# A change to a kernel

A Trainium2 kernel in raw Bass. Each change is traced through the code before it is run; then its result is given, and at the end why.

## The inputs

From the reference program:

~~~python
kernel_name = 'mk_xattn_ffn_d1_seqx_r8_f1d4cc'
~~~

The reference program's inputs, by name, type and shape:

~~~text
x: float32 [16, 64, 512]
ctx_4096: float32 [16, 64, 512]
fside_Bx32xSxS2_0: float32 [16, 32, 64, 64]
mask_BxSxS2_bk0: bool [16, 64, 64]
L0_xattn_Wq: float32 [512, 4096]
L0_xattn_Wk: float32 [512, 4096]
L0_xattn_Wv: float32 [512, 4096]
L0_xattn_Wo: float32 [4096, 512]
L0_ffn_base_W: float32 [512, 512]
L0_ffn_base_b: float32 [512]
L0_ffn_router_W: float32 [15, 512]
L0_ffn_router_b: float32 [15]
L0_ffn_A: float32 [8, 16, 512]
L0_ffn_B: float32 [8, 512, 16]
L0_ffn_expert_map: int32 [15]
~~~

## The kernel

This version passes the check below. Parts that the changes do not touch are left out, as marked.

~~~python
from contextlib import ExitStack
import concourse.bass as bass
from concourse import mybir
F32 = mybir.dt.float32
F32R = mybir.dt.float32r
U32 = mybir.dt.uint32
U8 = mybir.dt.uint8
I32 = mybir.dt.int32
ALU = mybir.AluOpType
ACT = mybir.ActivationFunctionType
AX = mybir.AxisListType
P = 128
B, S, D, H, DH = 16, 64, 512, 32, 128
T = B * S
NT = T // P
DC = D // P
HALF = T // 2
NB = B // 2
NP = H // 2
E, R, NR = 8, 16, 15
ER = E * R
ARW = 256
SCALE = float(DH) ** -0.5
LORA_SCALE = 2.0
EPS = 1e-5
NEG = -1e30
SLOT = {1: 0, 2: 1, 6: 2, 7: 3, 5: 4, 3: 5, 4: 6}
PROD = {k: p for p, k in SLOT.items()}
TW = {2: 1, 3: 0, 4: 2, 6: 3}
RAW = {0: (0, 0), 1: (1, 0), 5: (1, 1)}
NV, NK, NQ = 16, 16, 16
NBLK = NV + NK + NQ
NSET = 4 + NK + NQ
Q0 = NV + NK - 1
QA = NV + NK
def is_q(n):
    return n == Q0 or n > QA
def block_of_q(m):
    return QA + m if m else Q0
def wset(n):
    return n // 4 if n < NV else n - 12
def last_of(w):
    return 4 * w + 3 if w < 4 else w + 12
def tokens_of(n):
    return n if n < 4 else (n + 1) % 4
ORDER = [(1, 1), (0, 2), (1, 2), (0, 4), (0, 3), (0, 7), (1, 6), (1, 7), (2, 1), (2, 2), (1, 5), (1, 3), (2, 6),
# ... lines 47 to 52 left out
DONE = {step: i + 1 for i, step in enumerate(ORDER)}
FIRST_TURN = [0, 1, 4, 6, 10, 12, 14, 16]
SECOND_TURN = [2, 3, 5, 7, 11, 13, 15, 17]
AGAIN = (8, 9)
NTURN = 18
SUM_ORDER = [1, 2, 3, 0, 4, 5, 6, 7]
NFW = DC + DC // 2 + 1
NX = 4
NRB = NT // 2
RB = 11
BASE = 16512
def xattn_ffn(nc, x, ctx_in, bias_in, mask_in, Wq, Wk, Wv, Wo, base_W, base_b, router_W, router_b,
# ... lines 65 to 77 left out
    v_hbm = nc.dram_tensor("v_hbm", (H // 4, NT, P, 4 * DH), F32).ap()
    k_hbm = nc.dram_tensor("k_hbm", (H, P, T), F32).ap()
    with ExitStack() as stack:
        def at(name, offset, shape, dt=F32):
            return nc.alloc_sbuf_tensor_at(name, shape, dt, offset=BASE + offset)
        def bank(name):
            return stack.enter_context(nc.psum_tensor(name, [P, 512], F32))
        def sem(name):
            return stack.enter_context(nc.semaphore(name))
# ... lines 87 to 121 left out
        ar = [at("ar_hi", R2, [P, DC, ARW], F32R), at("ar_lo", R2 + 4096, [P, DC, ARW], F32R)]
# ... lines 123 to 131 left out
        pT = [at("pT0", R4 + 12288, [P, NT, S]), at("pT1", R4 + 6144, [P, NT, S])]
# ... lines 133 to 136 left out
        b12 = [at("b12_hi", R4 + 16384, [P, 2, HALF], F32R), at("b12_lo", R4 + 20480, [P, 2, HALF], F32R)]
# ... lines 138 to 177 left out
        pG = [pP[0], pP[1], pO[0], pO[1]]
# ... lines 179 to 182 left out
        pO_of = [pO, [pT_, pS]]
        def x_bank(n):
            return pP[0] if n > QA else (pP[0], pY[0])[n % 2]
        def y_bank(n):
            return pP[1] if n > QA else (pP[1], pY[1])[n % 2]
        def first_turn(j):
            return (pS, pO[0])[j % 2]
        def second_turn(j):
            return (pT_, pO[1])[j % 2]
# ... lines 192 to 210 left out
        b12_h, b12_l, a21_h, a21_l = sem("b12_h"), sem("b12_l"), sem("a21_h"), sem("a21_l")
# ... lines 212 to 220 left out
        o_full, o_hi, o_lo = sem("o_full"), sem("o_hi"), sem("o_lo")
# ... lines 222 to 228 left out
        def ffn_weight(n, part):
            src = pW[n]
            if n < DC // 2:
                c = 2 * n
                return (ar[part][:, c:c + 2, 0:ER + NR],
                        src[:, :].rearrange("p (c n) -> p c n", c=2)[:, :, 0:ER + NR])
            if n < NFW - 1:
                return fw[part][:, n - DC // 2, :], src[:, :]
            return bt[part][:, :], src[:, :]
        def of_parity(o, slot, i):
            return o[:, slot, :].rearrange("p (t i q) -> p t i q", i=2, q=S)[:, :, i, :]
        def raw_of(w):
            return (wv_raw, HALF) if w < 4 else (wk_raw[w % 2], DH)
        def raw_block(w, r, c):
            raw, width = raw_of(w)
            return raw[:, 2 * r:2 * r + 2, c * width:(c + 1) * width]
        def tw_of(w):
            return twv if w < 4 else twk
        def w_source(w, slot):
            return tw_of(w)[:, TW[slot], :, :] if slot in TW else raw_block(w, *RAW[slot])
        def w_part(w, part):
            return ((wv_hi, wv_lo) if w < 4 else (wk_hi, wk_lo))[part]
        def a_part(j, part):
            return ((co_hi, co_lo) if j < 4 else (xo_hi, xo_lo))[part]
        def tile_cols(j):
            return slice(j % 4 * P, (j % 4 + 1) * P)
        def piece(n, i):
            if is_q(n):
                return q[:, i % 2, i // 2 * HALF:(i // 2 + 1) * HALF]
            return stage[n % 2][i][:, :]
        def wait_piece(eng, n, i):
            if not is_q(n):
                if n >= 2:
                    eng.wait_ge(put[n % 2][i], 16 * (n // 2))
            elif n > QA:
                eng.wait_ge(s_full, 2 * (n - QA) - 1 + i % 2)
        def wait_raw(eng, w, *blocks):
            if w == 0:
                for r, c in blocks:
                    eng.wait_ge(ld_v0[r][c], 16)
            elif w < 4:
                eng.wait_ge(ld_wv, 16 * w)
            else:
                eng.wait_ge(ld_wk[w % 2], 16 * ((w - 4) // 2 + 1))
        def next_set(n):
            return wset(n + 1) if n + 1 < NBLK and wset(n + 1) != wset(n) else None
        def late_set(n):
            return wset(n) if n > 0 and wset(n - 1) != wset(n) else None
        def prep_at(n):
            if 18 <= n < 30 and n % 3 == 0:
                return 4 + (n - 18) // 3
            return None
        @block.sync
        def _(sp):
            def load_wv0(r, c):
                sp.dma_start(raw_block(0, r, c), wv_d[:, 2 * r:2 * r + 2, c * HALF:(c + 1) * HALF]
                             ).then_inc(ld_v0[r][c], 16)
            def load_ctx(t):
                sp.dma_start(ctx[:, t, :], ctx_d[:, t, :]).then_inc(ld_ctx[t], 16)
            def load_wv(w):
                sp.wait_ge(w_lo[5], w)
                sp.wait_ge(tw_made, 4 * w)
                sp.dma_start(wv_raw[:, :, :], wv_d[:, :, 2 * w * HALF:2 * (w + 1) * HALF]).then_inc(ld_wv, 16)
            def load_wk(w):
                if w >= 6:
                    sp.wait_ge(w_lo[5], w - 1)
                    sp.wait_ge(tw_made, 4 * (w - 1))
                n = w + 12
                src, m = (wq_d, max(n - QA, 0)) if is_q(n) else (wk_d, min(n - NV, NK - 1))
                sp.dma_start(wk_raw[w % 2][:, :, :], src[:, :, 2 * m * DH:2 * (m + 1) * DH]
                             ).then_inc(ld_wk[w % 2], 16)
            def load_bias(h):
                for f in range(2):
                    for i in range(2):
                        sp.dma_start(bias[h % 2][64 * f:64 * f + 64, i::2, :], bias_d[f, i, h]
                                     ).then_inc(ld_bias[h % 2], 16)
            def load_wo(i):
                sp.dma_start(wo_raw[:, :, :], wo_d[:, 2 * i:2 * i + 2, :]).then_inc(ld_wo, 16)
            def load_k(i):
                sp.dma_start(k[:, :, :], k_hbm[2 * i:2 * i + 2].rearrange("h p t -> p h t")).then_inc(ld_k, 16)
            def load_v(i):
                sp.dma_start(v[:, :, :], v_hbm[i // 2, :, :, i % 2 * 2 * DH:(i % 2 + 1) * 2 * DH]
                             .rearrange("t p n -> p t n")).then_inc(ld_v, 16)
            def store(n, i, made_):
                sp.wait_ge(made_, n + 1)
                if n < NV:
                    dst = v_hbm[n // 4 * 2 + i % 2, tokens_of(n) + 4 * (i // 2)]
                else:
                    dst = k_hbm[min(n - NV, NK - 1) * 2 + i % 2, :, i // 2 * HALF:(i // 2 + 1) * HALF]
                sp.dma_start(dst, stage[n % 2][i][:, :]).then_inc(put[n % 2][i], 16)
# ... lines 319 to 329 left out
            for n in range(QA):
                if n == Q0:
                    for i in range(4):
                        sp.wait_ge(put[1][i], 16 * (Q0 // 2))
                        sp.wait_ge(put[0][i], 16 * (NV // 2 + 1))
                    load_k(0)
                if 0 < n:
# ... lines 337 to 381 left out
            for i in range(NP - 1):
# ... lines 383 to 390 left out
                if i + 24 < NSET:
                    load_wk(i + 24)
                sp.wait_ge(o_full, 4 * (i + 1))
                load_v(i + 1)
                if i == NP - 4:
# ... lines 396 to 417 left out
            def rstd_of(n):
                pool.wait_ge(ve_made, n + 1)
                b = n % NX
                nc.gpsimd.tensor_tensor(rstd[:, b:b + 1], ve[:, b:b + 1], mhalf[:, :], ALU.pow).then_inc(rstd_made, 1)
# ... lines 422 to 441 left out
            def add_mask(h):
                pool.wait_ge(ld_bias[h % 2], 64 * (h // 2 + 1))
                b = bias[h % 2]
                nc.gpsimd.tensor_tensor(b[:, :, :], b[:, :, :], madd[:, :, :], ALU.add).then_inc(bias_made, 1)
# ... lines 446 to 473 left out
        def _(act):
            act.wait_ge(made0, 2)
            nc.scalar.activation(warm[:, :], mhalf[:, :], ACT.Exp).then_inc(warmed, 1)
            def copy_p1(n):
                act.wait_ge(prod, DONE[n, 1])
                if n >= 2:
                    act.wait_ge(c11_made, n)
                nc.scalar.copy(c1_s[:, :], x_bank(n)[:, :]).then_inc(c1_made, 1)
            def copy_u(n):
                act.wait_ge(prod, DONE[n, 6])
                if n >= 2:
                    act.wait_ge(c21_made, n - 1)
                nc.scalar.copy(u_s[n % 2][:, :], x_bank(n)[:, :]).then_inc(u_made, 1)
            def copy_v(n):
                act.wait_ge(prod, DONE[n, 5])
                if n >= 1:
                    act.wait_ge(c22_made, n)
                nc.scalar.copy(v_s[:, :], x_bank(n)[:, :]).then_inc(v_made, 1)
            def copy_c12(n):
                act.wait_ge(prod, DONE[n, 3])
                wait_piece(act, n, 1)
                nc.scalar.copy(piece(n, 1), x_bank(n)[:, :]).then_inc(c12_made, 1)
            def higher(w, slot):
                if w >= 1 and w != 4:
                    act.wait_ge(prod, DONE[last_of(w - 1), PROD[slot]])
                if slot in TW:
                    act.wait_ge(tw_made, 4 * w + 1 + TW[slot])
                else:
                    wait_raw(act, w, RAW[slot])
                nc.scalar.copy(w_part(w, 0)[:, slot, :, :], w_source(w, slot)).then_inc(w_hi[slot], 1)
            def first_high(j):
                act.wait_ge(turned, FIRST_TURN[j] + 1)
                nc.scalar.copy(a_part(j, 0)[:, 0:2, :, tile_cols(j)],
                               first_turn(j)[:, :].rearrange("p (k c t) -> p k c t", k=2, c=2)).then_inc(a01_hi, 1)
            def rows_out(j):
                act.wait_ge(turned, AGAIN[1] + 1 if j == 0 else SECOND_TURN[j] + 1)
                if j != 1:
                    act.wait_ge(sum_step, 4 * SUM_ORDER.index(j))
                nc.scalar.copy(low[j // 4][:, :, :], second_turn(j)[:, :].rearrange("p (c t) -> p c t", c=DC)
                               ).then_inc(low_made, 1)
            def last_high(j):
                cols = tile_cols(j)
                act.wait_ge(turned, SECOND_TURN[j] + 1)
                nc.scalar.copy(a_part(j, 0)[:, 6, :, cols],
                               second_turn(j)[:, 2 * P:4 * P].rearrange("p (c t) -> p c t", c=2)).then_inc(a6_hi, 1)
            def sums_high(j):
                act.wait_ge(sum_step, 4 * (SUM_ORDER.index(j) + 1))
                nc.scalar.copy(a_part(j, 0)[:, 2:6, :, tile_cols(j)], sums_a[j // 4][:, :, :, :]).then_inc(as_hi, 1)
            def piece_of_first(i, p, bank_, made_):
                act.wait_ge(prod, DONE[0, p])
                nc.scalar.copy(piece(0, i), bank_[:, :]).then_inc(made_, 1)
            first_high(0)
            higher(0, 0)
            first_high(1)
            higher(0, 1)
            last_high(0)
            act.wait_ge(turned, SECOND_TURN[0] + 1)
            nc.scalar.copy(a21[0][:, :, :], second_turn(0)[:, 0:2 * P].rearrange("p (c t) -> p c t", c=2)
                           ).then_inc(a21_h, 1)
            wait_raw(act, 0, (0, 1))
            nc.scalar.copy(b12[0][:, :, :], raw_block(0, 0, 1)).then_inc(b12_h, 1)
            rows_out(1)
            last_high(1)
            piece_of_first(0, 2, pP[0], c11_made)
            copy_p1(1)
            higher(0, 5)
            sums_high(1)
            piece_of_first(2, 4, pP[1], c21_made)
            higher(0, 3)
            piece_of_first(1, 3, pP[0], c12_made)
            higher(0, 2)
            piece_of_first(3, 7, pP[1], c22_made)
            first_high(2)
            copy_u(1)
            rows_out(2)
            last_high(2)
            higher(0, 4)
            copy_p1(2)
            sums_high(2)
            copy_v(1)
            higher(0, 6)
            copy_c12(1)
            copy_u(2)
            first_high(3)
            rows_out(3)
            last_high(3)
            copy_v(2)
            sums_high(3)
            for n in range(3, QA):
# ... lines 563 to 588 left out
                if w is not None:
                    higher(w, 4)
            def exp(h):
                act.wait_ge(sub_made, h + 1)
                nc.scalar.activation(pr[h % 2][:, :, :], pr[h % 2][:, :, :], ACT.Exp).then_inc(exp_made, 1)
            def turned_p(h):
                act.wait_ge(t_full, h + 1)
                if h >= 2:
                    act.wait_ge(o_full, 2 * (h - 1))
                nc.scalar.copy(pT[h % 2][:, :, :], pT_of[h % 2][:, :].rearrange("p (j q) -> p j q", q=64)
                               ).then_inc(t_made, 1)
            def o_high(h):
                i, s = h // 2, h % 2
                for n in range(2):
                    act.wait_ge(o_full, 2 * h + n + 1)
                    if s == 0 and n == 0 and i >= 1:
                        act.wait_ge(y_full, NT * i)
                    nc.scalar.copy(of_parity(oT[0], s, n), pO_of[s][n][:, :].rearrange("p (t q) -> p t q", q=S)
                                   ).then_inc(o_hi, 1)
            def wo_high(i):
                act.wait_ge(ld_wo, 16 * (i + 1))
                if i >= 2:
                    act.wait_ge(y_full, NT * (i - 1))
                nc.scalar.copy(wo[i % 2][0][:, :, :], wo_raw[:, :, :]).then_inc(wo_h, 1)
            def split_ffn(n):
                act.wait_ge(fw_full, n + 1)
                dst, src = ffn_weight(n, 0)
                if n == NFW - 1:
                    nc.scalar.mul(dst, src, LORA_SCALE).then_inc(fw_hi, 1)
                else:
                    nc.scalar.copy(dst, src).then_inc(fw_hi, 1)
            n, w, late = QA, next_set(QA), late_set(QA)
            copy_p1(n)
            higher(w, 0)
            copy_c12(n - 1)
            higher(late, 5)
            higher(w, 1)
            higher(late, 6)
            copy_u(n)
            higher(w, 2)
            exp(0)
            higher(w, 3)
            copy_v(n)
            higher(w, 4)
            copy_c12(n)
            higher(w, 5)
            exp(1)
            higher(w, 6)
            n, w = QA + 1, next_set(QA + 1)
            copy_p1(n)
            higher(w, 0)
            higher(w, 1)
            copy_u(n)
            higher(w, 2)
            higher(w, 3)
            wo_high(0)
            copy_v(n)
            higher(w, 4)
            copy_c12(n)
            higher(w, 5)
            higher(w, 6)
            def higher_of(w, slot):
                if w is not None:
                    higher(w, slot)
# ... lines 653 to 677 left out
            o_high(h)
            o_high(h + 1)
            exp(h + 2)
            split_ffn(0)
            split_ffn(1)
            exp(h + 3)
            split_ffn(2)
            split_ffn(3)
            wo_high(NP - 1)
            turned_p(h + 2)
            turned_p(h + 3)
            split_ffn(4)
            split_ffn(5)
            o_high(h + 2)
            o_high(h + 3)
            split_ffn(6)
            for i in range(NT + 1):
                if i < NT:
                    b = i % NX
                    act.wait_ge(shift_made, i + 1)
                    if i >= NX:
                        act.wait_ge(turned, NTURN + i - NX + 1)
                    nc.scalar.activation(xn2[:, b, :], y[:, i, :], ACT.Identity, scale=rstd[:, b:b + 1],
                                         bias=shift[:, b:b + 1]).then_inc(xn2_made, 1)
                if i >= 1:
                    t = i - 1
                    act.wait_ge(turned, NTURN + t + 1)
                    nc.scalar.copy(xT_hi[:, :, t * P:(t + 1) * P],
                                   pTurn[t % 2][:, :].rearrange("p (c t) -> p c t", c=DC)).then_inc(turned_hi, 1)
            for n in range(NT // NRB):
# ... lines 708 to 710 left out
            for t in range(NT):
                act.wait_ge(hwT_full, t + 1)
                nc.scalar.copy(hwT_hi[:, t % 2, :], pTurn[t % 2][:, 0:P]).then_inc(hwT_h, 1)
        @block.vector
        def _(dve):
            def lower(dst, src, hi, done):
                nc.vector.tensor_tensor(dst, src, hi.bitcast(F32), ALU.subtract).then_inc(done, 1)
            def lower_w(w, slot):
                dve.wait_ge(w_hi[slot], w + 1)
                lower(w_part(w, 1)[:, slot, :, :], w_source(w, slot), w_part(w, 0)[:, slot, :, :], w_lo[slot])
            def make_c11(n):
                dve.wait_ge(prod, DONE[n, 2])
                dve.wait_ge(c1_made, n)
                wait_piece(dve, n, 0)
                nc.vector.tensor_tensor(piece(n, 0), y_bank(n)[:, :], c1_s[:, :], ALU.add).then_inc(c11_made, 1)
            def make_c22(n):
                dve.wait_ge(prod, DONE[n, 7])
                dve.wait_ge(v_made, n)
                wait_piece(dve, n, 3)
                nc.vector.tensor_tensor(piece(n, 3), y_bank(n)[:, :], v_s[:, :], ALU.add).then_inc(c22_made, 1)
            def make_c21(n):
                dve.wait_ge(prod, DONE[n, 4])
                wait_piece(dve, n, 2)
                nc.vector.tensor_tensor(piece(n, 2), y_bank(n)[:, :], u_s[n % 2][:, :], ALU.add).then_inc(c21_made, 1)
            def first_low(j):
                cols = tile_cols(j)
                dve.wait_ge(a01_hi, j + 1)
                lower(a_part(j, 1)[:, 0:2, :, cols], first_turn(j)[:, :].rearrange("p (k c t) -> p k c t", k=2, c=2),
                      a_part(j, 0)[:, 0:2, :, cols], a01_lo)
            def last_low(j):
                cols = tile_cols(j)
                dve.wait_ge(a6_hi, j + 1)
                lower(a_part(j, 1)[:, 6, :, cols], second_turn(j)[:, 2 * P:4 * P].rearrange("p (c t) -> p c t", c=2),
                      a_part(j, 0)[:, 6, :, cols], a6_lo)
            def sums_of_a(j):
                low_, s, k = low[j // 4], sums_a[j // 4], SUM_ORDER.index(j)
                one = first_turn(j)[:, :].rearrange("p (k c t) -> p k c t", k=2, c=2)
                dve.wait_ge(low_made, k + 1)
                if k >= 1:
                    dve.wait_ge(as_lo, k)
                nc.vector.tensor_tensor(s[:, 2, :, :], low_[:, 0:2, :], low_[:, 2:4, :], ALU.add).then_inc(sum_step, 1)
                if j >= 3:
                    first_low(j)
                dve.wait_ge(sum_step, 4 * k + 1)
                nc.vector.tensor_tensor(s[:, 0, :, :], s[:, 2, :, :], one[:, 0, :, :], ALU.subtract
                                        ).then_inc(sum_step, 1)
                nc.vector.tensor_tensor(s[:, 1, :, :], one[:, 0, :, :], low_[:, 0:2, :], ALU.subtract
                                        ).then_inc(sum_step, 1)
                dve.wait_ge(sum_step, 4 * k + 2)
                nc.vector.tensor_tensor(s[:, 3, :, :], one[:, 1, :, :], s[:, 0, :, :], ALU.subtract
                                        ).then_inc(sum_step, 1)
                if j >= 1:
                    last_low(j)
            def sums_low(j):
                cols = tile_cols(j)
                dve.wait_ge(as_hi, SUM_ORDER.index(j) + 1)
                lower(a_part(j, 1)[:, 2:6, :, cols], sums_a[j // 4][:, :, :, :], a_part(j, 0)[:, 2:6, :, cols], as_lo)
            def sums(n, t):
                nc.vector.bn_stats(st[:, n % NX, :], y[:, t, :]).then_inc(ln_step, 1)
            def aggregate(n):
                nc.vector.bn_aggr(mv[:, n % NX, :], st[:, n % NX, :]).then_inc(ln_step, 1)
            def plus_eps(n):
                b = n % NX
                nc.vector.tensor_scalar(ve[:, b:b + 1], mv[:, b, 1:2], EPS, None, ALU.add
                                        ).then_inc(ve_made, 1)
            def moments(n):
                dve.wait_ge(ln_step, 2 * n + 1)
                aggregate(n)
            def add_eps(n):
                dve.wait_ge(ln_step, 2 * n + 2)
                plus_eps(n)
            def moments_of_x(n):
                for m, t in ((2 * n, n), (2 * n + 1, n + 4)):
                    dve.wait_ge(ld_x[t], 16)
                    sums(m, t)
                for m in (2 * n, 2 * n + 1):
                    dve.wait_ge(ln_step, 4 * n + m - 2 * n + 1)
                    aggregate(m)
                for m in (2 * n, 2 * n + 1):
                    dve.wait_ge(ln_step, 4 * n + m - 2 * n + 3)
                    plus_eps(m)
            def normalise(n):
                for m, t in ((2 * n, n), (2 * n + 1, n + 4)):
                    b = m % NX
                    dve.wait_ge(rstd_made, m + 1)
                    if m >= NX:
                        dve.wait_ge(turned, 10 + m - NX + 1)
                    nc.vector.tensor_scalar(xn[:, b, :], y[:, t, :], mv[:, b, 0:1], rstd[:, b:b + 1],
                                            ALU.subtract, ALU.mult).then_inc(xn_made, 1)
            def first_t3():
                for rc in ((0, 1), (1, 1)):
                    dve.wait_ge(ld_v0[rc[0]][rc[1]], 16)
                nc.vector.tensor_tensor(twv[:, 0, :, :], raw_block(0, 1, 1), raw_block(0, 0, 1), ALU.subtract
                                        ).then_inc(tw_made, 1)
            def first_t2():
                dve.wait_ge(tw_made, 1)
                nc.vector.tensor_tensor(twv[:, 1, :, :], twv[:, 0, :, :], raw_block(0, 0, 0), ALU.add
                                        ).then_inc(tw_made, 1)
            def first_t1():
                nc.vector.tensor_tensor(twv[:, 2, :, :], raw_block(0, 0, 1), raw_block(0, 0, 0), ALU.subtract
                                        ).then_inc(tw_made, 1)
            def first_t4():
                dve.wait_ge(tw_made, 2)
                nc.vector.tensor_tensor(twv[:, 3, :, :], raw_block(0, 1, 0), twv[:, 1, :, :], ALU.subtract
                                        ).then_inc(tw_made, 1)
            lower_w(0, 0)
            first_low(0)
            first_low(1)
            lower_w(0, 1)
            dve.wait_ge(a21_h, 1)
            last_low(0)
            lower(a21[1][:, :, :], second_turn(0)[:, 0:2 * P].rearrange("p (c t) -> p c t", c=2), a21[0][:, :, :],
                  a21_l)
            dve.wait_ge(b12_h, 1)
            lower(b12[1][:, :, :], raw_block(0, 0, 1), b12[0][:, :, :], b12_l)
            sums_of_a(1)
            lower_w(0, 5)
            sums_low(1)
            first_t3()
            first_t2()
            lower_w(0, 3)
            lower_w(0, 2)
            make_c11(1)
            first_low(2)
            first_t1()
            first_t4()
            lower_w(0, 4)
            sums_of_a(2)
            make_c11(2)
            sums_low(2)
            lower_w(0, 6)
            make_c22(1)
            sums_of_a(3)
            make_c21(1)
            make_c22(2)
            sums_low(3)
            for n in range(3, QA):
                w, late, j = next_set(n), late_set(n), prep_at(n)
                if w is not None:
                    lower_w(w, 0)
                if late is not None:
                    lower_w(late, 5)
                make_c11(n)
                if w is not None:
                    lower_w(w, 1)
                make_c21(n - 1)
                if late is not None:
                    lower_w(late, 6)
                if j is not None:
                    sums_of_a(j)
                if w is not None:
                    lower_w(w, 2)
# ... lines 863 to 879 left out
                if 17 <= n < 29 and n % 3 == 2:
                    normalise((n - 17) // 3)
            def split_ffn(n):
                dve.wait_ge(fw_hi, n + 1)
                dst, src = ffn_weight(n, 1)
                hi, _ = ffn_weight(n, 0)
                if n == NFW - 1:
                    nc.vector.scalar_tensor_tensor(out=dst, in0=src, scalar=LORA_SCALE, in1=hi.bitcast(F32),
                                                   op0=ALU.mult, op1=ALU.subtract).then_inc(fw_lo, 1)
                else:
                    lower(dst, src, hi, fw_lo)
            last_pair = NP - 1
            def add_tile(pair, t):
                if pair < 0:
                    return
                dve.wait_ge(y_full, pair * NT + (t + 1))
                src = pL[t % 4] if pair == last_pair else pY[t % 2]
                nc.vector.tensor_tensor(y[:, t, :], y[:, t, :], src[:, :], ALU.add).then_inc(y_added, 1)
            def biased(h):
                dve.wait_ge(s_full, h + 1)
                dve.wait_ge(bias_made, h + 1)
                if h >= 2:
                    dve.wait_ge(t_full, h - 1)
                nc.vector.scalar_tensor_tensor(out=pr[h % 2][:, :, :],
                                               in0=pY[h % 2][:, :].rearrange("p (b k) -> p b k", k=S),
                                               scalar=SCALE, in1=bias[h % 2][:, :, :], op0=ALU.mult,
                                               op1=ALU.add).then_inc(s_read, 1)
            def largest(h):
                dve.wait_ge(s_read, h + 1)
                nc.vector.tensor_reduce(mx[h % 2][:, :], pr[h % 2][:, :, :], AX.X, ALU.max).then_inc(sm_step, 1)
            def less_max(h):
                dve.wait_ge(sm_step, 8 * (h // 2) + h % 2 + 1)
                nc.vector.tensor_tensor(pr[h % 2][:, :, :], pr[h % 2][:, :, :],
                                        mx[h % 2][:, :].unsqueeze(2).to_broadcast([P, NB, S]),
                                        ALU.subtract).then_inc(sub_made, 1)
            def add_up(h):
                c = 8 * (h // 2) + 3 * (h % 2) + 2
                dve.wait_ge(exp_made, h + 1)
                nc.vector.tensor_reduce(sm[h % 2][:, :], pr[h % 2][:, :, :], AX.X, ALU.add).then_inc(sm_step, 1)
                dve.wait_ge(sm_step, c + 1)
                nc.vector.reciprocal(rs[h % 2][:, :], sm[h % 2][:, :]).then_inc(sm_step, 1)
                dve.wait_ge(sm_step, c + 2)
                nc.vector.tensor_tensor(rs[h % 2][:, :], rs[h % 2][:, :], some[:, :], ALU.mult).then_inc(sm_step, 1)
            def weights(h):
                dve.wait_ge(sm_step, 8 * (h // 2) + 3 * (h % 2) + 5)
                nc.vector.tensor_tensor(pr[h % 2][:, :, :], pr[h % 2][:, :, :],
                                        rs[h % 2][:, :].unsqueeze(2).to_broadcast([P, NB, S]),
                                        ALU.mult).then_inc(p_made, 1)
            def o_low(h, n):
                s = h % 2
                dve.wait_ge(o_hi, 2 * h + n + 1)
                lower(of_parity(oT[1], s, n), pO_of[s][n][:, :].rearrange("p (t q) -> p t q", q=S),
                      of_parity(oT[0], s, n), o_lo)
            def lower_wo(i):
                dve.wait_ge(wo_h, i + 1)
                hi, lo = wo[i % 2]
                lower(lo[:, :, :], wo_raw[:, :, :], hi[:, :, :], wo_l)
            def lower_of(w, slot):
                if w is not None:
                    lower_w(w, slot)
            n, w, late = QA, next_set(QA), late_set(QA)
            lower_w(w, 0)
            lower_w(late, 5)
            make_c11(n)
            lower_w(w, 1)
            make_c21(n - 1)
            lower_w(late, 6)
            biased(0)
            lower_w(w, 2)
            largest(0)
            biased(1)
            less_max(0)
            largest(1)
            lower_w(w, 3)
            less_max(1)
            make_c22(n)
            lower_w(w, 4)
            add_up(0)
            lower_w(w, 5)
            make_c21(n)
            n, w2 = QA + 1, next_set(QA + 1)
            weights(0)
            lower_w(w, 6)
            lower_w(w2, 0)
            make_c11(n)
            add_up(1)
            lower_w(w2, 1)
            weights(1)
            lower_w(w2, 2)
            lower_w(w2, 3)
            make_c22(n)
            lower_w(w2, 4)
            lower_wo(0)
# ... lines 973 to 1034 left out
            add_tile(i, 1)
            add_up(h + 2)
            add_tile(i, 2)
            weights(h + 2)
            add_tile(i, 3)
            add_up(h + 3)
            split_ffn(2)
            add_tile(i, 4)
            weights(h + 3)
            split_ffn(3)
            add_tile(i, 5)
            add_tile(i, 6)
            add_tile(i, 7)
            lower_wo(NP - 1)
            o_low(h + 2, 0)
            o_low(h + 2, 1)
            split_ffn(4)
            split_ffn(5)
            o_low(h + 3, 0)
            o_low(h + 3, 1)
            split_ffn(6)
            dve.wait_ge(sel_made, E)
            for part in range(2):
                ins = nc.vector.memset(ar[part][:, :, ER + NR:ARW].bitcast(U32), 0)
            ins.then_inc(sel_made, 1)
            def chain(ins, n):
                ins.then_inc(r_step, 1)
                dve.wait_ge(r_step, n + 1)
            def two(bank_):
                return bank_[:, :].rearrange("p (t n) -> p t n", t=2)
            def keep(k):
                n = k * RB
                tiles = slice(k * NRB, (k + 1) * NRB)
                dve.wait_ge(g_full, (k + 1) * NRB)
                for i in (2 * k, 2 * k + 1):
# ... lines 1070 to 1120 left out
            def lower_hw(t):
                dve.wait_ge(hwT_h, t + 1)
                lower(hwT_lo[:, t % 2, :], pTurn[t % 2][:, 0:P], hwT_hi[:, t % 2, :], hwT_l)
            def plus_bb(t):
                nc.vector.tensor_tensor(y[:, t, :], y[:, t, :], bb[:, :], ALU.add).then_inc(yb_made, 1)
# ... lines 1126 to 1142 left out
        def _(pe):
            def product(bank_, pairs, first=True, last=True, read_between=False):
                terms = [(a[i], b[j]) for a, b in pairs for i, j in ((0, 0), (1, 0), (0, 1))]
                for n, (a, b) in enumerate(terms):
                    mm = nc.tensor.matmul(bank_, a, b, start=first and n == 0, stop=last and n == len(terms) - 1,
                                          skip_group_check=read_between)
                return mm
            def of_slots(j, slot, w):
                cols, hi, lo = tile_cols(j), w_part(w, 0), w_part(w, 1)
                return [((co_hi[:, slot, c, cols], co_lo[:, slot, c, cols]), (hi[:, slot, c, :], lo[:, slot, c, :]))
                        for c in range(2)]
            def times(n, p):
                w, slot = wset(n), SLOT[p]
                pe.wait_ge(w_lo[slot], w + 1)
                if n < 4 or n in (7, Q0):
                    j = 7 if n == Q0 else n % 7
                    if 2 <= slot <= 5:
                        pe.wait_ge(as_lo, SUM_ORDER.index(j) + 1)
                    else:
                        pe.wait_ge(a6_lo if slot == 6 else a01_lo, j + 1)
                if p in (1, 2):
                    before = n - 1 if n > QA else n - 2
                    if n == 2:
                        pe.wait_ge(c12_made if p == 1 else c22_made, 1)
                    elif before >= 0:
                        pe.wait_ge(c12_made if p == 1 else c21_made, before + 1)
                else:
                    pe.wait_ge({6: c1_made, 7: c11_made, 5: u_made, 3: v_made, 4: c22_made}[p],
                               n + 1 if p in (7, 4) else n)
                hi, lo = w_part(w, 0), w_part(w, 1)
                if n < NV:
                    pairs = of_slots(tokens_of(n), slot, w)
                else:
                    ah, al = (xo_hi, xo_lo) if is_q(n) else (co_hi, co_lo)
                    pairs = [((hi[:, slot, c, :], lo[:, slot, c, :]), (ah[:, slot, c, :], al[:, slot, c, :]))
                             for c in range(2)]
                dst = (x_bank if p in (1, 6, 5, 3) else y_bank)(n)
                product(dst[:, :], pairs, first=p in (1, 2, 7), last=p in (2, 3, 4), read_between=True).then_inc(prod, 1)
            def turn(src, dst):
                for c in range(DC):
                    mm = nc.tensor.transpose(dst[:, c * P:(c + 1) * P], src[:, c * P:(c + 1) * P], ident[:, :])
                mm.then_inc(turned, 1)
            def turn_ctx(t, dst):
                pe.wait_ge(ld_ctx[t], 16)
                turn(ctx[:, t, :], dst)
            def turn_pair(j):
# ... lines 1189 to 1198 left out
                else:
# ... lines 1200 to 1202 left out
                    turn(xn[:, (m + 1) % NX, :], second_turn(j))
            def warm_up(count):
                for _ in range(count):
                    nc.tensor.transpose(pY[1][:, 0:P], ident[:, :], ident[:, :])
            pe.wait_ge(made, 1)
            cols0 = tile_cols(0)
            a21_b12 = [((a21[0][:, c, :], a21[1][:, c, :]), (b12[0][:, c, :], b12[1][:, c, :])) for c in range(2)]
            a11_b12 = [((co_hi[:, 0, c, cols0], co_lo[:, 0, c, cols0]), (b12[0][:, c, :], b12[1][:, c, :]))
                       for c in range(2)]
            a21_b11 = [((a21[0][:, c, :], a21[1][:, c, :]), (wv_hi[:, 0, c, :], wv_lo[:, 0, c, :])) for c in range(2)]
            a22_b21 = [((co_hi[:, 6, c, cols0], co_lo[:, 6, c, cols0]), (wv_hi[:, 1, c, :], wv_lo[:, 1, c, :]))
                       for c in range(2)]
            a12_b22 = [((co_hi[:, 1, c, cols0], co_lo[:, 1, c, cols0]), (wv_hi[:, 5, c, :], wv_lo[:, 5, c, :]))
                       for c in range(2)]
            a22_b22 = [((co_hi[:, 6, c, cols0], co_lo[:, 6, c, cols0]), (wv_hi[:, 5, c, :], wv_lo[:, 5, c, :]))
                       for c in range(2)]
            warm_up(8)
            turn_ctx(0, first_turn(0))
            warm_up(4)
            turn_ctx(1, first_turn(1))
            warm_up(8)
            pe.wait_ge(w_lo[0], 1)
            pe.wait_ge(a01_lo, 1)
            product(pP[0][:, :], of_slots(0, 0, 0), last=False)
            times(1, 1)
            turn_ctx(4, second_turn(0))
            pe.wait_ge(w_lo[1], 1)
            product(pP[0][:, :], of_slots(0, 1, 0), first=False).then_inc(prod, 1)
            times(1, 2)
            turn_ctx(5, second_turn(1))
            pe.wait_ge(a21_l, 1)
            product(pP[1][:, :], a21_b11, last=False)
            pe.wait_ge(a6_lo, 1)
            product(pP[1][:, :], a22_b21, first=False).then_inc(prod, 1)
            pe.wait_ge(c11_made, 1)
            pe.wait_ge(b12_l, 1)
            product(pP[0][:, :], a11_b12, last=False)
            pe.wait_ge(w_lo[5], 1)
            product(pP[0][:, :], a12_b22, first=False).then_inc(prod, 1)
            pe.wait_ge(c21_made, 1)
            product(pP[1][:, :], a21_b12, last=False)
            product(pP[1][:, :], a22_b22, first=False).then_inc(prod, 1)
            turn_pair(2)
            times(1, 6)
# ... lines 1247 to 1271 left out
            def scores(h):
                m, s = h // 2, h % 2
                n = block_of_q(m)
                if s == 0:
                    pe.wait_ge(ld_k, 16 * (m + 1))
                pe.wait_ge(c12_made if s else c11_made, n + 1)
                if m == 0:
                    pe.wait_ge(c21_made if s else c12_made, Q0 + 1)
                elif m == 1:
                    pe.wait_ge(s_read, s + 1)
                else:
                    pe.wait_ge(y_added, NT * (m - 1) - 1 + s)
                for blk in range(NB):
                    if blk == NB // 2:
                        pe.wait_ge(c22_made if s else c21_made, n + 1)
                    for half in range(2):
                        b = 4 * (blk // 2) + 2 * half + blk % 2
                        mm = nc.tensor.matmul(pY[s][64 * half:64 * half + 64, blk * S:(blk + 1) * S],
                                              q[:, s, b * S:(b + 1) * S], k[:, s, b * S:(b + 1) * S],
                                              start=True, stop=True)
                mm.then_inc(s_full, 1)
            def turn_p(h):
                pe.wait_ge(p_made, h + 1)
                if h >= 2:
                    pe.wait_ge(o_lo, 4 * (h // 2))
                for j in range(NB // 2):
                    mm = nc.tensor.transpose(pT_of[h % 2][:, j * P:(j + 1) * P],
                                             pr[h % 2][:, 2 * j:2 * j + 2, :].rearrange("p a k -> p (a k)"), ident[:, :])
                mm.then_inc(t_full, 1)
            def times_v(h):
                s = h % 2
                if s == 0:
                    pe.wait_ge(ld_v, 16 * (h // 2 + 1))
                    pe.wait_ge(t_made, h + 1)
                else:
                    pe.wait_ge(t_made, h + 1)
                for t in range(NT):
                    for d in range(2):
                        for i in range(2):
                            rows = slice(64 * i, 64 * i + 64)
                            mm = nc.tensor.matmul(pO_of[s][i][64 * d:64 * d + 64, t * S:(t + 1) * S],
                                                  v[rows, t, s * DH + 64 * d:s * DH + 64 * d + 64],
                                                  pT[s][rows, t, :], start=True, stop=True)
                            if t == NT - 1 and d == 1:
                                mm.then_inc(o_full, 1)
            def times_wo(pair, t, heads=(0, 1)):
                if pair < last_pair:
                    if t == 0:
                        pe.wait_ge(wo_l, pair + 1)
                        pe.wait_ge(o_lo, 4 * (pair + 1))
                    if t < 2:
                        pe.wait_ge(s_read, 2 * pair + 3 + t)
                    else:
                        pe.wait_ge(y_added, pair * NT + t - 1)
                dst = pL[t % 4] if pair == last_pair else pY[t % 2]
                cols = slice(t * P, (t + 1) * P)
                o, w = oT, wo[pair % 2]
                mm = product(dst[:, :], [((o[0][:, i, cols], o[1][:, i, cols]), (w[0][:, i, :], w[1][:, i, :]))
                                         for i in heads], first=heads[0] == 0, last=heads[-1] == 1)
                if heads[-1] == 1:
                    mm.then_inc(y_full, 1)
            def ffn_weights(n):
                dst = pW[n]
                if n == 0:
                    pe.wait_ge(ld_a, 32)
                    pe.wait_ge(c12_made, NBLK)
                    pe.wait_ge(c21_made, NBLK)
                elif n == DC // 2:
                    pe.wait_ge(ld_ffn, 16 * (1 + DC))
                if n >= 2:
                    pe.wait_ge(fw_lo, n - 1)
                if n < DC // 2:
                    for i in range(2):
                        c = 2 * n + i
                        nc.tensor.transpose(dst[:, i * ARW:i * ARW + ER], a_raw[:, c * P:(c + 1) * P],
                                            ident[:, :])
                        mm = nc.tensor.transpose(dst[:, i * ARW + ER:i * ARW + ER + NR],
                                                 r_raw[:, c * P:(c + 1) * P], ident[0:NR, 0:NR])
                elif n < NFW - 1:
                    d = n - DC // 2
                    for o in range(DC):
                        mm = nc.tensor.transpose(dst[:, o * P:(o + 1) * P], bw_raw[:, o, d * P:(d + 1) * P],
                                                 ident[:, :])
                else:
                    for o in range(DC):
                        mm = nc.tensor.transpose(dst[:, o * P:(o + 1) * P], b_raw[:, o, :], ident[:, :])
                mm.then_inc(fw_full, 1)
            n = QA
            times(n, 1)
            times(n - 1, 3)
            times(n, 2)
            times(n - 1, 4)
            times(n, 6)
            scores(0)
            scores(1)
            for p in (7, 5, 3, 4):
                times(n, p)
            for p in (1, 2, 6, 7, 5, 3, 4):
                times(n + 1, p)
            for i in range(NP - 2):
                n = QA + 2 + i
                h = 2 * i
                turn_p(h)
                turn_p(h + 1)
                scores(h + 2)
                scores(h + 3)
# ... lines 1378 to 1399 left out
            scores(h + 3)
            ffn_weights(0)
            ffn_weights(1)
            for t in range(4):
                times_wo(i, t)
            ffn_weights(2)
            ffn_weights(3)
            for t in range(4, NT):
                times_wo(i, t)
            turn_p(h + 2)
            turn_p(h + 3)
            ffn_weights(4)
            ffn_weights(5)
            times_v(h + 2)
            times_v(h + 3)
            ffn_weights(6)
            def turn_last(t):
                pe.wait_ge(xn2_made, t + 1)
                if t >= 2:
                    pe.wait_ge(turned_lo, t - 1)
                turn(xn2[:, t % NX, :], pTurn[t % 2])
            def xt_parts(t):
                cols = slice(t * P, (t + 1) * P)
                return [(xT_hi[:, c, cols], xT_lo[:, c, cols]) for c in range(DC)]
            def h_and_logits(t):
                pe.wait_ge(turned_lo, t + 1)
                if t == 0:
                    pe.wait_ge(fw_lo, NFW)
                    pe.wait_ge(sel_made, E + 1)
                product(pG[t // 2][:, t % 2 * ARW:(t % 2 + 1) * ARW],
                        [(xt, (ar[0][:, c, :], ar[1][:, c, :])) for c, xt in enumerate(xt_parts(t))]
                        ).then_inc(g_full, 1)
            def base(t):
                if t >= 4:
                    pe.wait_ge(out_made, t - 3)
                elif t >= 2:
                    pe.wait_ge(hw_made, NRB)
                product(pF[t % 4][:, :], [(xt, (fw[0][:, c, :], fw[1][:, c, :])) for c, xt in enumerate(xt_parts(t))],
                        last=False)
            def turn_hw(t):
                pe.wait_ge(hw_made, t + 1)
                if t >= 2:
                    pe.wait_ge(hwT_l, t - 1)
                nc.tensor.transpose(pTurn[t % 2][:, 0:P], hw[:, t, :], ident[:, :]).then_inc(hwT_full, 1)
            def lora(t):
                pe.wait_ge(hwT_l, t + 1)
                product(pF[t % 4][:, :], [((hwT_hi[:, t % 2, :], hwT_lo[:, t % 2, :]), (bt[0][:, :], bt[1][:, :]))],
                        first=False).then_inc(f_full, 1)
# ... lines 1448 to 1481 left out
_INS = ["x", "ctx_4096", "fside_Bx32xSxS2_0", "mask_BxSxS2_bk0", "L0_xattn_Wq", "L0_xattn_Wk", "L0_xattn_Wv",
        "L0_xattn_Wo", "L0_ffn_base_W", "L0_ffn_base_b", "L0_ffn_router_W", "L0_ffn_router_b", "L0_ffn_A",
        "L0_ffn_B", "L0_ffn_expert_map"]
def kernel(**inputs):
# ... lines 1486 to 1491 left out
    for name in _INS:
        a = _np.ascontiguousarray(inputs[name])
        arrays[f"in_{name}"] = a
        args.append(nc.dram_tensor(f"in_{name}", a.shape, _mybir.dt.from_np(a.dtype), kind="ExternalInput").ap())
    out = nc.dram_tensor("out_0", (B, S, D), _mybir.dt.float32, kind="ExternalOutput").ap()
# ... lines 1497 to 1500 left out
~~~

## The check

Each version is built for the chip and then run in the instruction-level simulator with its race detector on. The run must end, and the outputs must be finite and agree with the reference within bounds. A version can fail by a data race, a semaphore race, a deadlock, NaN or inf, wrong values, a read of memory that it has not written, or a refusal by the build. The simulator fills memory that was never written with NaN and refuses most reads of bytes that still belong to an earlier tile. The race detector takes semaphore waits and drains, with what follows from them, as order. Queue order serves between TensorE's matmuls and transposes, except in the row-tile case below; on another engine it does not order a compute instruction's write after an earlier compute instruction's read, whatever the distance. It also counts as data races, when nothing orders them, two engines on one PSUM bank and 32-partition quadrant, reads included; two matmuls from different row tiles of one tiling mode into one bank and quadrant; and two Pool instructions in which different Q7 cores both read or both write the same 16 partitions, the cores being counted from each operand's start partition. A wait on an engine's compute instruction covers its earlier compute instructions. Most reads of SBUF or PSUM bytes last written under another tensor's name are refused, padding included.

## Change 1, to the kernel above

~~~diff
--- before.py
+++ after.py
@@ -20,6 +20,7 @@
 E, R, NR = 8, 16, 15
 ER = E * R
 ARW = 256
+GW = 144
 SCALE = float(DH) ** -0.5
 LORA_SCALE = 2.0
 EPS = 1e-5
@@ -526,22 +527,22 @@
             higher(0, 0)
             first_high(1)
             higher(0, 1)
+            wait_raw(act, 0, (0, 1))
+            nc.scalar.copy(b12[0][:, :, :], raw_block(0, 0, 1)).then_inc(b12_h, 1)
+            higher(0, 5)
             last_high(0)
             act.wait_ge(turned, SECOND_TURN[0] + 1)
             nc.scalar.copy(a21[0][:, :, :], second_turn(0)[:, 0:2 * P].rearrange("p (c t) -> p c t", c=2)
                            ).then_inc(a21_h, 1)
-            wait_raw(act, 0, (0, 1))
-            nc.scalar.copy(b12[0][:, :, :], raw_block(0, 0, 1)).then_inc(b12_h, 1)
             rows_out(1)
             last_high(1)
             piece_of_first(0, 2, pP[0], c11_made)
             copy_p1(1)
-            higher(0, 5)
+            higher(0, 3)
             sums_high(1)
             piece_of_first(2, 4, pP[1], c21_made)
-            higher(0, 3)
+            higher(0, 2)
             piece_of_first(1, 3, pP[0], c12_made)
-            higher(0, 2)
             piece_of_first(3, 7, pP[1], c22_made)
             first_high(2)
             copy_u(1)
@@ -549,8 +550,8 @@
             last_high(2)
             higher(0, 4)
             copy_p1(2)
+            copy_v(1)
             sums_high(2)
-            copy_v(1)
             higher(0, 6)
             copy_c12(1)
             copy_u(2)
@@ -626,10 +627,10 @@
             higher(late, 6)
             copy_u(n)
             higher(w, 2)
-            exp(0)
             higher(w, 3)
             copy_v(n)
             higher(w, 4)
+            exp(0)
             copy_c12(n)
             higher(w, 5)
             exp(1)
@@ -684,13 +685,13 @@
             split_ffn(2)
             split_ffn(3)
             wo_high(NP - 1)
+            split_ffn(4)
             turned_p(h + 2)
             turned_p(h + 3)
-            split_ffn(4)
             split_ffn(5)
+            split_ffn(6)
             o_high(h + 2)
             o_high(h + 3)
-            split_ffn(6)
             for i in range(NT + 1):
                 if i < NT:
                     b = i % NX
@@ -813,22 +814,22 @@
                 dve.wait_ge(tw_made, 2)
                 nc.vector.tensor_tensor(twv[:, 3, :, :], raw_block(0, 1, 0), twv[:, 1, :, :], ALU.subtract
                                         ).then_inc(tw_made, 1)
+            first_low(0)
             lower_w(0, 0)
-            first_low(0)
             first_low(1)
             lower_w(0, 1)
+            dve.wait_ge(b12_h, 1)
+            lower(b12[1][:, :, :], raw_block(0, 0, 1), b12[0][:, :, :], b12_l)
+            first_t3()
             dve.wait_ge(a21_h, 1)
             last_low(0)
             lower(a21[1][:, :, :], second_turn(0)[:, 0:2 * P].rearrange("p (c t) -> p c t", c=2), a21[0][:, :, :],
                   a21_l)
-            dve.wait_ge(b12_h, 1)
-            lower(b12[1][:, :, :], raw_block(0, 0, 1), b12[0][:, :, :], b12_l)
+            first_t2()
+            lower_w(0, 5)
             sums_of_a(1)
-            lower_w(0, 5)
+            lower_w(0, 3)
             sums_low(1)
-            first_t3()
-            first_t2()
-            lower_w(0, 3)
             lower_w(0, 2)
             make_c11(1)
             first_low(2)
@@ -846,11 +847,14 @@
             sums_low(3)
             for n in range(3, QA):
                 w, late, j = next_set(n), late_set(n), prep_at(n)
+                if n < NV:
+                    make_c11(n)
                 if w is not None:
                     lower_w(w, 0)
                 if late is not None:
                     lower_w(late, 5)
-                make_c11(n)
+                if n >= NV:
+                    make_c11(n)
                 if w is not None:
                     lower_w(w, 1)
                 make_c21(n - 1)
@@ -944,22 +948,22 @@
             lower_w(w, 1)
             make_c21(n - 1)
             lower_w(late, 6)
+            lower_w(w, 2)
+            lower_w(w, 3)
             biased(0)
-            lower_w(w, 2)
+            make_c22(n)
             largest(0)
             biased(1)
             less_max(0)
             largest(1)
-            lower_w(w, 3)
             less_max(1)
-            make_c22(n)
             lower_w(w, 4)
-            add_up(0)
             lower_w(w, 5)
             make_c21(n)
             n, w2 = QA + 1, next_set(QA + 1)
+            add_up(0)
+            lower_w(w, 6)
             weights(0)
-            lower_w(w, 6)
             lower_w(w2, 0)
             make_c11(n)
             add_up(1)
@@ -1044,14 +1048,14 @@
             split_ffn(3)
             add_tile(i, 5)
             add_tile(i, 6)
+            split_ffn(4)
             add_tile(i, 7)
             lower_wo(NP - 1)
             o_low(h + 2, 0)
             o_low(h + 2, 1)
-            split_ffn(4)
-            split_ffn(5)
             o_low(h + 3, 0)
             o_low(h + 3, 1)
+            split_ffn(5)
             split_ffn(6)
             dve.wait_ge(sel_made, E)
             for part in range(2):
@@ -1218,9 +1222,8 @@
                        for c in range(2)]
             warm_up(8)
             turn_ctx(0, first_turn(0))
-            warm_up(4)
+            warm_up(14)
             turn_ctx(1, first_turn(1))
-            warm_up(8)
             pe.wait_ge(w_lo[0], 1)
             pe.wait_ge(a01_lo, 1)
             product(pP[0][:, :], of_slots(0, 0, 0), last=False)
@@ -1306,14 +1309,12 @@
                 else:
                     pe.wait_ge(t_made, h + 1)
                 for t in range(NT):
-                    for d in range(2):
-                        for i in range(2):
-                            rows = slice(64 * i, 64 * i + 64)
-                            mm = nc.tensor.matmul(pO_of[s][i][64 * d:64 * d + 64, t * S:(t + 1) * S],
-                                                  v[rows, t, s * DH + 64 * d:s * DH + 64 * d + 64],
-                                                  pT[s][rows, t, :], start=True, stop=True)
-                            if t == NT - 1 and d == 1:
-                                mm.then_inc(o_full, 1)
+                    for i in range(2):
+                        rows = slice(64 * i, 64 * i + 64)
+                        mm = nc.tensor.matmul(pO_of[s][i][:, t * S:(t + 1) * S], v[rows, t, s * DH:(s + 1) * DH],
+                                              pT[s][rows, t, :], start=True, stop=True)
+                        if t == NT - 1:
+                            mm.then_inc(o_full, 1)
             def times_wo(pair, t, heads=(0, 1)):
                 if pair < last_pair:
                     if t == 0:
@@ -1361,11 +1362,12 @@
             times(n - 1, 3)
             times(n, 2)
             times(n - 1, 4)
-            times(n, 6)
+            for p in (6, 7, 5):
+                times(n, p)
             scores(0)
             scores(1)
-            for p in (7, 5, 3, 4):
-                times(n, p)
+            times(n, 3)
+            times(n, 4)
             for p in (1, 2, 6, 7, 5, 3, 4):
                 times(n + 1, p)
             for i in range(NP - 2):
@@ -1406,13 +1408,14 @@
             ffn_weights(3)
             for t in range(4, NT):
                 times_wo(i, t)
+                if t == 5:
+                    ffn_weights(4)
             turn_p(h + 2)
             turn_p(h + 3)
-            ffn_weights(4)
             ffn_weights(5)
+            ffn_weights(6)
             times_v(h + 2)
             times_v(h + 3)
-            ffn_weights(6)
             def turn_last(t):
                 pe.wait_ge(xn2_made, t + 1)
                 if t >= 2:
@@ -1426,8 +1429,8 @@
                 if t == 0:
                     pe.wait_ge(fw_lo, NFW)
                     pe.wait_ge(sel_made, E + 1)
-                product(pG[t // 2][:, t % 2 * ARW:(t % 2 + 1) * ARW],
-                        [(xt, (ar[0][:, c, :], ar[1][:, c, :])) for c, xt in enumerate(xt_parts(t))]
+                product(pG[t // 2][:, t % 2 * ARW:t % 2 * ARW + GW],
+                        [(xt, (ar[0][:, c, 0:GW], ar[1][:, c, 0:GW])) for c, xt in enumerate(xt_parts(t))]
                         ).then_inc(g_full, 1)
             def base(t):
                 if t >= 4:
~~~

### Trace

1. The hunks, in the diff's order.
 - `GW = 144` is new.
 - ACT start: `b12[0]` copy and `higher(0, 5)` move ahead of `last_high(0)`; `higher(0, 3)` and `higher(0, 2)` move up; `copy_v(1)` passes `sums_high(2)`.
 - ACT at QA: `exp(0)` moves behind `higher(w, 4)`. ACT tail: `split_ffn(4)` precedes `turned_p`; 5 and 6 precede `o_high`.
 - DVE start: `first_low(0)` leads; `b12[1]`, `first_t3`, `first_t2`, `lower_w(0, 5)` and `lower_w(0, 3)` move up.
 - DVE loop: `make_c11(n)` leads for `n < NV`. DVE at QA: the softmax parts move among the lowers. DVE tail: split 4 moves up before `add_tile(i, 7)`, 5 down after every `o_low`.
 - PE: warm-ups move; `times_v` loses its `d` loop; scores follow p = 6, 7, 5; `ffn_weights(4..6)` move up; `h_and_logits` writes 144 columns per tile.

2. Does `GW` cover what is used? `ER + NR` is 128 + 15 = 143, so column 143 is one pad column. Columns from 143 are cleared by `memset(ar[part][:, :, ER + NR:ARW]...)`, and PE waits `sel_made` for E + 1. The weight columns 0:143 are covered by `fw_lo >= NFW`. Outputs are 0:144 and 256:400 of one bank, in sequence, each a complete group, so the second `first_mm` clears no partial sum that is still needed. The first 143 columns keep their values. The columns `keep` takes are left out; useful ones end at 143.

3. ACT and DVE at the start: is there a cycle?
 - ACT: `first_high(0)` needs turned 1, `first_high(1)` turned 2. `b12_h` and `higher(0, 5)` need only loads (0,1) and (1,1).
 - DVE's `b12` lower, `first_t3` and `first_t2` need those and `tw_made` 1.
 - PE passes `w_lo[0]`, a01_lo 1, then 2 in `times(1, 1)`; prod 1; turned 3; `w_lo[1]`; prod 2 and 3; turned 4.
 - ACT `last_high(0)` needs turned 3 and `rows_out(1)` turned 4, both available. `a21_l` and a6_lo 1 give prod 4.
 - ACT `piece_of_first(0, 2...)` needs prod 2 and gives c11_made 1. Prod 5 needs that, `b12_l` and `w_lo[5]`; DVE issues the last before `sums_of_a(1)`.

4. The moved `lower_w(0, 3)` now stands before `sums_low(1)`. It waits `w_hi[3]`; ACT's `higher(0, 3)` waits tw_made 1 and follows prod 2 and `copy_p1(1)` (prod 1). `sums_high(1)` needs sum_step 4, given by the earlier `sums_of_a(1)`. `lower_w(0, 2)` needs ACT past prod 4, and `higher(0, 2)` needs tw_made 2, set by `first_t2` earlier. `times(1, 6)` then has `w_lo[2]` and as_lo 1. No circle.

5. `copy_v(1)` before `sums_high(2)`: it needs prod 11, step (1, 5). Before that PE meets (1, 7), (2, 1), (2, 2): `w_lo[3]`, c11_made 2, a01_lo 3, c12_made 1 and c22_made 1. DVE supplies `lower_w(0, 3)`, `make_c11(1)` and `first_low(2)`, and ACT the rest, ahead of this point. (1, 5) needs `w_lo[4]`, u_made 1 and as_lo 1, not tile 2's sums. `turn_pair` is partly left out. (2, 6), needing as_lo 2, is step 13, after it.

6. Can `load_wv(1)` overwrite `wv_raw` under a reader? It waits `w_lo[5] >= 1` and `tw_made >= 4`. Lowers 0, 1 and b12 precede `lower_w(0, 5)` on DVE; ACT's copies of the other three blocks precede `higher(0, 5)`, whose signal DVE awaited. The `first_t` readers are covered by tw_made 4.

7. The loop: `make_c11(n)` ahead of `lower_w(w, 0)` and `lower_w(late, 5)`. At n = 3 it needs (3, 2) and c1_made 3. Set 0 is all lowered; a01_lo 4 came in `sums_of_a(3)`. At n = 4, (4, 1) and (4, 2) use slots 0 and 1 of set 1, lowered at n = 3; (3, 3) uses set 0's slot 5. c21_made 3 comes from `make_c21(2)` at n = 3. At n = 15 the same holds with set 3; n = 16 keeps the old order. ACT's `higher` waits prod, loads and twisted weights, not the two lowers now behind.

8. QA, n = 32, w = 21, late = 20. PE: (32, 7) needs c11_made 33, from `make_c11(32)`; (32, 5) needs u_made 32. ACT reaches `copy_u`, `higher(21, 2)` on (32, 6), `higher(21, 3)` on (32, 7). DVE's early `lower_w(21, 2)` and `(21, 3)` therefore complete before the scores are needed. scores(0) and (1) need c12_made, c21_made, c22_made of 32, all block 31, done earlier. The prod sequence 6, 7, 5, 3, 4 is unchanged, so DONE still matches.

9. `biased(0)` gets s_full 1. `make_c22(32)` needs v_made 32; ACT's `copy_v` needs (32, 5), before the scores. `exp(0)` follows `higher(21, 4)` and needs `less_max(0)`, which precedes `lower_w(21, 4)` on DVE. `lower_w(21, 5)` needs ACT past `exp(0)` and `copy_c12(32)`, with (32, 3) on PE after scores(1). `lower_w(21, 6)` follows `exp(1)`, served by `less_max(1)`. sm_step is still climbed largest 0, largest 1, add_up 0 (3 to 5), so every threshold keeps its producer. `weights(0)` keeps sm_step 5.

10. `times_v`: t = 0, i = 0 reads `v` rows 0:64, 128 columns, into `pO_of[s][0]`; i = 1 rows 64:128 into `pO_of[s][1]`. Do the two row tiles share a bank? For s = 0 they are pO[0] and pO[1]; for s = 1, pT_ and pS. Distinct. Output partition d is v column d, as the two halves gave before. At t = 7 each i increments once, so o_full rises 2 per head, matching `2 * h + n + 1`. K = 64 at 0 or 64 and M = 128 at column 0 are aligned tiles. Each matmul is its own complete group.

11. Tail, h + 2 = 30, i = 14. `ffn_weights(4)` waits fw_lo 3, split 2, before `add_tile(i, 4)` on DVE; it follows `times_wo(14, 5)`, needing only `add_tile` 3. `add_tile(i, 6)` needs `times_wo` 6, behind that, which has its producers. DVE split 4 needs ACT split 4, behind `wo_high(15)`: y_full 112 is old; ld_wo 256 comes from SP lines partly left out. `ffn_weights(5)` needs split 3, `ffn_weights(6)` split 4, both ahead of the `o_low` group. `times_v` needs t_made, and ACT's `turned_p` precedes split 5. ACT's splits 5 and 6 need PE work ahead of `times_v`. No circle.

12. Does an early `ffn_weights(6)` or a late split 5 collide in a bank? `ffn_weights(0)` waits c12_made and c21_made of NBLK, which free pP[0] and pP[1]; `fw_lo >= n - 1` fits two alternating banks. The `pW`, `pL` and `bt` placements are left out, so an overlay of bt with v, or a pL bank on pP[1], cannot be excluded, nor shown. `h_and_logits` still waits all seven fw_lo before writing pG's pP banks.

13. Weighing: no printed line yields a fault. The riskiest new access is the 128-row `times_v` output, closed by `pO_of[s][i]` giving each row tile its own bank and by the two o_full increments. What remains is the unseen placement of bt and pL around the moved splits; if it bites, it would be a data race. The forecast is a pass.

Verdict before the run: it passes the check (chance of passing: 79 in 100).

### Result

The version passed the check. It also gave the right result on a Trainium2 chip.

## Why change 1 passed

A near version deadlocked:

~~~text
DeadlockException: Deadlock detected!
simulate(): machine quiescent with 10 timeline(s) still parked — deadlock:
  Core 0: PE is stuck at I-10703 (EventSemaphore, just before kernel.py:1150): fw_lo (Sem209) is 6 and must be >= 7. Everything found on this core that adds to it has run; DVE I-5304 (TensorScalarPtr, kernel.py:891) is the last in program order.
  Core 0: ACT is stuck at I-3123 (TensorCopy, kernel.py:706): turned (Sem153) is 21 and must be >= 22. PE I-10721 (Matmult, kernel.py:1186) would add 1, but comes 17 instructions after I-10703, where PE is stuck; 4 more instructions would add to it.
[cut]
~~~

From that version to this one:

~~~diff
--- before.py
+++ after.py
@@ -1056,4 +1056,5 @@
             o_low(h + 3, 0)
             o_low(h + 3, 1)
+            split_ffn(5)
             split_ffn(6)
             dve.wait_ge(sel_made, E)
~~~

The place most easily broken is the DVE tail, where this change takes `split_ffn(4)` and `split_ffn(5)` out from between the `o_low` calls, putting 4 before `add_tile(i, 7)` and 5 after the last `o_low`. This move is safe; losing a call is not. Each `split_ffn(n)` adds 1 to `fw_lo`, and NFW = 4 + 2 + 1 = 7. PE's first `h_and_logits` runs `pe.wait_ge(fw_lo, NFW)`. The passing version calls n = 0 to 6, so 7 arrives.

The near version differs by one missing line, `split_ffn(5)`. Six calls remain, and the message says so: `fw_lo` "is 6 and must be >= 7", with everything found that adds to it already run. DVE I-5304 (TensorScalarPtr) is likely `split_ffn(6)`, the only scaled split. Earlier waits hide the loss: `ffn_weights(6)` asks only for 5, met by splits 0 to 4. ACT's stop (`turned` 21, needs 22 = NTURN + 3 + 1) follows from it, since PE's adding instruction comes after its stuck wait.

The order is also free of a cycle: `split_ffn(4)` on DVE stands ahead of the `o_low` calls, while ACT's splits 5 and 6 stand ahead of `o_high`. The deciding rule, a wait needs enough increments, comes from the code and the message.

The trace in hindsight. Steps 11 and 12 decided it: 11 orders the tail without a cycle (`fw_lo` 3 for `ffn_weights(4)`, `y_added` 116 for `times_wo(14, 5)`), and 12 names the line the near version stalls on, "waits all seven fw_lo". Neither counts the seven calls that supply it; that count was one remaining risk. Step 1 lists one move too many: `ffn_weights(5)` stays between `turn_p` and `times_v`, and only 4 and 6 move up. Step 12 leaves open the placement of `pW`, `pL` and `bt`, whose lines are left out; the pass shows no overlay that the simulator detects, and the chip run gave the right result. Step 5 rests partly on `turn_pair`, and step 11 on left-out `ld_wo` loads. Step 8's "done earlier" for block 31's `c22_made` has its producer on left-out lines, though PE's `times(n - 1, 4)` already waits for 32 of it ahead of the scores.

To carry over. When calls that each raise a semaphore are moved between places on a queue, count the calls left and compare the sum with the largest wait on that semaphore, since smaller waits may still be met with one call missing.
